# A change to a kernel

A Trainium2 kernel in raw Bass. Each change is traced through the code before it is run; then its result is given, and at the end why.

## The inputs

From the reference program:

~~~python
kernel_name = 'mk_gnn_preln_d4_gnn_r64_570b59'
~~~

The reference program's inputs, by name, type and shape:

~~~text
x: float32 [100000, 64]
src: int32 [25000]
dst: int32 [25000]
edge_attr_32: float32 [25000, 32]
L0_gnn_W_msg_w: float32 [64, 160]
L0_gnn_W_msg_b: float32 [64]
L0_gnn_W_w: float32 [128, 160]
L0_gnn_W_b: float32 [128]
L0_gnn_a: float32 [128, 1]
L1_gnn_fc_w: float32 [64, 64]
L1_gnn_fc_b: float32 [64]
L2_gnn_W1: float32 [64, 64]
L2_gnn_b1: float32 [64]
L2_gnn_W2: float32 [64, 64]
L2_gnn_b2: float32 [64]
L3_gnn_W1: float32 [64, 64]
L3_gnn_b1: float32 [64]
L3_gnn_W2: float32 [64, 64]
L3_gnn_b2: float32 [64]
~~~

## The kernel

This version passes the check below. Parts that the changes do not touch are left out, as marked.

~~~python
from contextlib import ExitStack
from functools import partial
import concourse.bass as bass
from concourse import mybir
from concourse.alu_op_type import AluOpType as ALU
F32 = mybir.dt.float32
F16 = mybir.dt.float16
I32 = mybir.dt.int32
U8 = mybir.dt.uint8
ACT = mybir.ActivationFunctionType
AX = mybir.AxisListType
P = 128
N = 100000
E = 25000
# ... lines 15 to 17 left out
TILES = 2 * HQ
HE = HQ * P
EPAD = TILES * P
# ... lines 21 to 23 left out
GP = 4
GROUPS = -(-HQ // GP)
W = GP * P
# ... lines 27 to 31 left out
HALF = LO // 2
# ... lines 33 to 37 left out
XRING = 4
FIRST = 4
# ... lines 40 to 47 stand in the diff
NORMS = "ABD"
INSIDE = "CEF"
TICKS = UNITS + 7
SHARE = dict(A=1.0, B=0.36, C=1.0, D=0.36, E=1.0, F=0.9)
GAP = dict(A=0, B=2, C=2, D=2, E=2, F=0)
# ... lines 53 to 56 left out
    for st, g in order:
# ... lines 58 to 65 left out
ORDER = [(st, g) for st in STAGES for g in range(GROUPS)]
TICKS_OF = node_ticks(ORDER)
# ... lines 68 to 77 left out
def need(eng, sem, value, cap=None):
    if isinstance(value, int):
        if value <= 0:
            return
        if cap is not None:
            value = min(value, cap)
    eng.wait_ge(sem, value)
def sems(nc, ctx, prefix, names):
    def made(name, keys):
        return {k: one(f"{prefix}_{name}{k}", ctx, nc) for k in keys}
    out = {}
    for name, _, ring in (n.partition(":") for n in names.split()):
        if ring == "n":
            out[name] = made(name, (1, 2, 3))
        elif ring:
            out[name] = made(name, range(int(ring)))
        else:
            out[name] = one(f"{prefix}_{name}", ctx, nc)
    return out
def one(name, ctx, nc):
    sem = nc.alloc_semaphore(name)
    ctx.phase_sems.append(sem)
    return sem
class Phase:
    def __init__(self, nc):
        self.nc, self.buffers, self.phase_sems = nc, ExitStack(), []
    def enter_context(self, buffer):
        return self.buffers.enter_context(buffer)
    def __enter__(self):
        return self
    def __exit__(self, kind, error, trace):
        if kind is None:
            self.nc.clear_and_free_semaphores(self.phase_sems)
            self.nc.all_engine_barrier()
        self.buffers.close()
def build(nc, A, out):
    with ExitStack() as top:
        def sb(name, shape, dt=F32, ctx=top):
            return ctx.enter_context(nc.sbuf_tensor(name, shape, dt))
        def dram(name, shape, dt=F32):
            return nc.dram_tensor(name, shape, dt).ap()
        bank = [top.enter_context(nc.psum_tensor(f"bank{i}", [P, 512], F32)) for i in range(8)]
        C = dict(
            ident=sb("ident", [P, P]), center=sb("center", [P, P]), mean=sb("mean", [P, P]),
            eps=sb("eps", [P, 1]), wconv=sb("wconv", [P, 4, P]), bias=sb("bias", [P, 4]),
# ... lines 123 to 130 left out
        D = dict(
            table=dram("node_table", (HI * LO, 2)),
            same=dram("same_rows", (2, HE), U8), so=dram("so_rows", (2, HE)), f2=dram("f2_rows", (2, HE)),
            att=dram("att_rows", (2, HE)), lx=dram("source_rows", (P, COLS)),
            slots=[dram(f"slot_rows{i}", (2 * P, COLS)) for i in range(5)],
# ... lines 136 to 141 stand in the diff
                wm_e=sb("wm_e", [F, P], F32, early), v_s=sb("v_s", [P, 2], F32, early),
                v_d=sb("v_d", [P, 2], F32, early), v_e=sb("v_e", [F, 2], F32, early), c0=sb("c0", [P, 1], F32, early),
# ... lines 144 to 155 left out
def index_phase(K, outer):
    nc, A, C, D, bank = K["nc"], K["A"], K["C"], K["D"], K["bank"]
    H = dict(
# ... lines 159 to 164 left out
    H["landed"] = sems(nc, held, "fr", f"xs_in:{XRING} xd_in:{XRING}")
    H["held"] = held.phase_sems
    with Phase(nc) as ctx:
        def sb(name, shape, dt=F32):
            return ctx.enter_context(nc.sbuf_tensor(name, shape, dt))
# ... lines 170 to 193 left out
        a_rep = sb("a_rep", [P, P])
        fcw = sb("fcw2", [F, 2, F])
# ... lines 196 to 202 stand in the diff
            def _(v):
                n = [0]
# ... lines 205 to 314 left out
                for o, at, rows_ in ((C["v_s"], 256, F), (C["v_d"], 257, F), (C["v_e"], 258, EF)):
                    for i in range(2):
                        part = slice(i * rows_, i * rows_ + rows_)
# ... lines 318 to 343 left out
            def _(sp):
                def load(dst_ap, src_ap, sem=s["weights"]):
# ... lines 346 to 395 left out
                for h in range(2):
                    load(D["same"][h:h + 1, :].rearrange("o (c k) -> (o c) k", k=256),
                         same8[64 * h:64 * h + ROWS, :], s["stored"])
                sp.wait_ge(s["v"], mark["factor"])
                for h in range(2):
                    load(D["f2"][h:h + 1, :].rearrange("o (c k) -> (o c) k", k=256),
                         inv2[64 * h:64 * h + ROWS, :], s["stored"])
# ... lines 403 to 408 stand in the diff
                def columns(i, a):
                    for j in range(2):
# ... lines 411 to 460 left out
def fetch_node_rows(eng, A, C, H, i, at=None):
# ... lines 462 to 465 left out
    index, sem = (C["dst"], H["landed"]["xd_in"][k]) if target else (C["src"], H["landed"]["xs_in"][k])
# ... lines 467 to 469 left out
def front_phase(K, H):
    nc, A, C, D, bank = K["nc"], K["A"], K["C"], K["D"], K["bank"]
    n = GROUPS
    R, RH, XR = 4, 16, XRING
    with Phase(nc) as ctx:
        ctx.phase_sems.extend(H["held"])
        def sb(name, shape, dt=F32):
            return ctx.enter_context(nc.sbuf_tensor(f"fr_{name}", shape, dt))
# ... lines 478 to 482 left out
        xin = H["xin"]
        cent, square, hh = sb("cent", [P, 2 * W]), sb("square", [P, 2 * W]), sb("hh", [P, 2, 2 * W])
        var, lnv, rstd = (sb(a, [P, 16]) for a in ("var", "lnv", "rstd"))
        h1T, hdT, eT = sb("h1T", [P, W]), sb("hdT", [P, W]), sb("eT", [F, W])
# ... lines 487 to 493 stand in the diff
        def w_of(g):
            return pairs_of(g) * P
        def tiles(g):
            return 2 * pairs_of(g)
        def rows3(a, g):
            return a[:, 0:2 * w_of(g)].rearrange("p (t f) -> p t f", f=F)
# ... lines 500 to 504 left out
        def landed(g):
            return 16 * sum(tiles(j) for j in range(g + 1) if j % XR == g % XR)
        def counts(g):
# ... lines 508 to 514 stand in the diff
                    k = g % 2
                    if g >= 2:
# ... lines 517 to 519 left out
                    at = EPAD - g * W - m * P
                    sp.dma_start(e[:, 0:m, 0, :], A["edge_attr_32"][g * W:g * W + m * P, :]
                                 .rearrange("(q p) f -> p q f", p=P)).then_inc(s["edges"][k], 16)
                    if g > 0:
                        sp.dma_start(e[:, 0:m, 1, :], A["edge_attr_32"][at:at + m * P, :]
                                     .rearrange("(q p) f -> p q f", p=P)).then_inc(s["edges"][k], 16)
                    else:
                        whole = (E - at) // P
                        sp.dma_start(e[:, 0:whole, 1, :], A["edge_attr_32"][at:at + whole * P, :]
                                     .rearrange("(q p) f -> p q f", p=P)).then_inc(s["edges"][k], 16)
                        sp.dma_start(e[0:E - at - whole * P, whole, 1, :], A["edge_attr_32"][at + whole * P:E, :]) \
                            .then_inc(s["edges"][k], 16)
                def keep_rows(g):
                    k, w = g % XR, w_of(g)
                    sp.wait_ge(s["xd_in"][k], landed(g))
                    sp.dma_start(of_group(D["res"][0], g), xin[:, k, w:2 * w]).then_inc(s["kxd"][k], 16)
                def keep_h(g):
                    sp.wait_ge(s["hh"], g + 1)
                    sp.dma_start(of_group(D["local"][0], g), hh[:, g % 2, 0:w_of(g)]).then_inc(s["kh"][g % 2], 16)
                    sp.wait_ge(s["x2"], g + 1)
# ... lines 540 to 548 left out
                sp.wait_ge(s["zeroed"], 1)
                load_edges(0)
                for t in range(n + 2):
# ... lines 552 to 557 left out
                    if t == last_count + 1:
                        sp.wait_ge(s["tabled"], 4)
                        sp.wait_ge(s["rooted"], 2)
                        sp.dma_start(D["table"].rearrange("(p m l) c -> p m l c", m=2, p=HI), tab[:, :, :, :]) \
                            .then_inc(s["stored"], 16)
                    if 0 <= t - 2 < n:
                        keep_logits(t - 2)
                for k in range(XR):
                    times = (n - k + XR - 1) // XR * 16
                    sp.wait_ge(s["kxd"][k], times)
                for k in range(2):
# ... lines 569 to 575 stand in the diff
                for i in range(EARLY, 2 * TILES):
                    g = i // (4 * GP)
                    if i % (4 * GP) == 0 and g >= XR:
                        gp.wait_ge(s["x2"], g - XR + 1)
                        gp.wait_ge(s["kxd"][g % XR], g // XR * 16)
                    fetch_node_rows(gp, A, C, H, i)
# ... lines 582 to 588 stand in the diff
                    k, kd = t % R, t % RH
                    pe.wait_ge(s["hot"], t + 1)
                    pe.wait_ge(s["hot_d"], 2 * t + 2)
                    for m in range(2):
                        part = slice(m * HALF, m * HALF + HALF)
# ... lines 594 to 599 left out
                    last.then_inc(s["counted"], 1)
                def turns(g):
                    k = g % 2
                    pe.wait_ge(s["edges"][k], 16 * (2 * (g // 2 + 1) + (1 if k == 0 else 0)))
# ... lines 604 to 653 left out
            def _(act):
                act.preload_act_table_set("natural_log_exp_and_others")
                def hot_d(t):
# ... lines 657 to 715 left out
            def _(v):
                def hot(t):
# ... lines 718 to 729 left out
                    v.tensor_reduce(mean[:, 0:2 * tiles(g)], rows3(x, g), AX.X, ALU.add).then_inc(s["mean"], 1)
# ... lines 731 to 739 left out
                def variance(g):
                    v.wait_ge(s["squared"], g + 1)
                    v.tensor_reduce(var[:, 0:2 * tiles(g)], rows3(square, g), AX.X, ALU.add).then_inc(s["var"], 1)
                def normalise(g):
# ... lines 744 to 754 left out
                    if g >= 2:
                        v.wait_ge(s["kx2"][k], g // 2 * 16)
                    v.tensor_tensor(x2[:, k, 0:w_of(g)], xin[:, g % XR, 0:w_of(g)], hh[:, k, 0:w_of(g)], ALU.add) \
                        .then_inc(s["x2"], 1)
                v.memset(edge[:, :, :], 0.0).then_inc(s["zeroed"], 1)
                for t in range(LEAD):
                    hot(t)
                for t in range(n + 1):
# ... lines 763 to 774 left out
                    if t == last_count:
                        v.wait_ge(s["counted"], TILES)
                        for m in range(2):
                            v.tensor_scalar(deg[:, m, :], bank[m][:, 0:HALF], 1.0, None, ALU.max).then_inc(s["tabled"], 1)
                        for m in range(2):
                            v.tensor_copy(tab[:, m, :, 0], bank[2 + m][:, 0:HALF]).then_inc(s["tabled"], 1)
def softmax_phase(K):
    nc, C, D, bank = K["nc"], K["C"], K["D"], K["bank"]
    with Phase(nc) as ctx:
        def sb(name, shape, dt=F32):
            return ctx.enter_context(nc.sbuf_tensor(f"sm_{name}", shape, dt))
        logit = sb("logit", [P, 256])
        seam, gap, peak, ends, top = (sb(a, [P, 256]) for a in ("seam", "gap", "peak", "ends", "top"))
        weight, total, share = sb("weight", [P, 256]), sb("total", [P, 256]), sb("share", [P, 256])
# ... lines 789 to 799 stand in the diff
                    n[0] += 1
                    ins.then_inc(s["v"], 1)
# ... lines 802 to 859 left out
            def _(pe):
                eye, one_ = C["ident"][0:KP, 0:KP], unit[0:1, 0:1]
                def row(name, a, at):
                    pe.wait_ge(s["v"], mark[name])
                    pe.matmul(bank[0][0:1, 0:KP], a[0:KP, at:at + 1], eye, start=True, stop=True).then_inc(s["pe"], 1)
# ... lines 865 to 875 left out
            def _(act):
                act.wait_ge(s["v"], mark["shifted"])
                act.activation(weight[0:KP, :], weight[0:KP, :], ACT.Exp).then_inc(s["act"], 1)
            @block.gpsimd
# ... lines 880 to 886 stand in the diff
                    sp.dma_start(C["same"][F * h:F * h + F, :], D["same"][h:h + 1, :].broadcast_to([F, HE])) \
                        .then_inc(s["stored"], 16)
                sp.wait_ge(s["v"], mark["att"])
                for h in range(2):
# ... lines 891 to 897 stand in the diff
        def sb(name, r, shape=W):
            return ctx.enter_context(K["nc"].sbuf_tensor(f"node_{name}", [P, r, shape], F32))
        self.x_in, self.x2, self.res, self.x3 = sb("x_in", 3), sb("x2", 2), sb("res", 2), sb("x3", 3)
# ... lines 901 to 907 stand in the diff
                      "squared:n var:n std:n rstd:n h:n conv1:n act:n conv2:n local_t:4 local_rows:4 mean1 cent1 x2_rows")
    def rows_of(self, a, u):
        first = node_first(u)
# ... lines 911 to 913 left out
def node_sync(K, nd, sp):
    s, n, D = nd.s, UNITS, K["D"]
# ... lines 916 to 923 left out
    def keep_local(kind, u):
        w = pairs_of(u) * P
        sp.wait_ge(s["local_rows"][kind], u + 1)
        sp.dma_start(D["local"][LOCAL_ROWS[kind]][:, u * W:u * W + w], nd.rows[:, kind, 0:w]) \
            .then_inc(s["stored"][kind], 16)
# ... lines 929 to 948 left out
def node_tensor(K, nd, pe):
    s, n, C, bank = nd.s, UNITS, K["C"], K["bank"]
# ... lines 951 to 962 left out
    def variance(i, u):
        pe.wait_ge(s["squared"][i], u + 1)
        pe.matmul(bank[4][:, :], C["mean"][:, :], nd.square[:, i - 1, :], start=True, stop=True) \
            .then_inc(s["var"][i], 1)
# ... lines 967 to 1052 left out
def node_scalar(K, nd, act):
    s, n, C, bank = nd.s, UNITS, K["C"], K["bank"]
# ... lines 1055 to 1074 left out
    def squares(i, u):
        act.wait_ge(s["centered"][i], u + 1)
        need(act, s["var"][i], u)
        act.activation(nd.square[:, i - 1, :], bank[i][:, :], ACT.Square).then_inc(s["squared"][i], 1)
# ... lines 1079 to 1136 left out
def node_vector(K, nd, v):
    s, n, C, bank = nd.s, UNITS, K["C"], K["bank"]
    def rows3(a):
        return a.rearrange("p (t f) -> p t f", f=F)
# ... lines 1141 to 1158 left out
    def tail(t):
# ... lines 1160 to 1164 left out
            v.tensor_tensor(nd.res[:, u % 2, :], nd.x2[:, u % 2, :], h, ALU.add).then_inc(s["res"], 1)
# ... lines 1166 to 1170 left out
            v.scalar_tensor_tensor(nd.x3[:, u % 3, :], bank[5][:, :], C["bias"][:, 1:2], nd.res[:, u % 2, :],
                                   ALU.add, ALU.add).then_inc(s["x3"], 1)
# ... lines 1173 to 1176 left out
            v.tensor_reduce(nd.var[:, 0, :], rows3(nd.square[:, 0, :]), AX.X, ALU.add).then_inc(s["var"][1], 1)
        if LOCALS <= t - 5 < n:
# ... lines 1179 to 1181 left out
            v.scalar_tensor_tensor(bank[1][:, :], bank[1][:, :], C["bias"][:, 3:4], nd.h[3][:, u % 2, :],
                                   ALU.add, ALU.add).then_inc(s["y"], 1)
# ... lines 1184 to 1186 left out
            v.scalar_tensor_tensor(nd.x4[:, u % 2, :], bank[1][:, :], 0.0, nd.x3[:, u % 3, :],
                                   ALU.max, ALU.add).then_inc(s["x4"], 1)
        if own_norm(t):
            i = norms_until(t)
            v.wait_ge(s["rstd"][1], i + 1)
# ... lines 1192 to 1197 left out
def main_phase(K):
    nc, A, C, D, bank = K["nc"], K["A"], K["C"], K["D"], K["bank"]
    R = 4
    with Phase(nc) as ctx:
        def sb(name, r, shape=W):
            return ctx.enter_context(nc.sbuf_tensor(f"mn_{name}", [P, r, shape], F32))
        nd = Nodes(K, ctx)
        ring, aux, rin = sb("ring", R), sb("aux", 2), sb("rin", 3)
# ... lines 1206 to 1213 stand in the diff
        vi = ctx.enter_context(nc.sbuf_tensor("mn_vi", [P, TILES], I32))
        wi = ctx.enter_context(nc.sbuf_tensor("mn_wi", [P, TILES], I32))
        carry = ctx.enter_context(nc.sbuf_tensor("mn_carry", [1, P], F32))
        final = ctx.enter_context(nc.sbuf_tensor("mn_final", [1, P], F32))
        unit = ctx.enter_context(nc.sbuf_tensor("mn_unit", [1, 1], F32))
        far_i = ctx.enter_context(nc.sbuf_tensor("mn_far_i", [1, TILES], I32))
        far = ctx.enter_context(nc.sbuf_tensor("mn_far", [1, TILES], F32))
        low = ctx.enter_context(nc.sbuf_tensor("mn_low", [1, HQ], F32))
# ... lines 1222 to 1229 stand in the diff
            return 2 * pairs_of(g)
        def rows3(a, g):
            return a[:, 0:w_of(g)].rearrange("p (t f) -> p t f", f=F)
        def of_group(a, g):
            return a[:, g * W:g * W + w_of(g)]
        def group3(a, g):
            return of_group(a, g).rearrange("p (t f) -> p t f", f=F)
        def wide(col, g, at=0):
# ... lines 1238 to 1243 stand in the diff
        order, ticks = ORDER, TICKS_OF
        late_looks = TILES - LOOK_FRONT - LOOK_SOFT
        mark = {}
        def at(st, g):
            return STAGES.index(st) * n + g
        def norm_at(st, g):
            return NORMS.index(st) * n + g
        def x_at(st, g):
            return "ABDF".index(st) * n + g
        def evicted(eng, st, g):
            if st in "CE":
                eng.wait_ge(s["row"], at(st, g) - n + 1)
            elif st == "B":
                eng.wait_ge(s["part"], g + 1)
            else:
                eng.wait_ge(s["x"], x_at(st, g) + 1)
        def gathers(i):
            return 16 * sum(tiles(j % n) for j in range(n, i + 1) if j % R == i % R)
        def fcol_uses(i):
# ... lines 1263 to 1269 stand in the diff
                    i = at(st, g)
                    k = i % R
                    w = w_of(g)
# ... lines 1273 to 1281 left out
                    else:
                        if st in "DF":
                            v.wait_ge(s["row"], i - 2 * n + 1)
# ... lines 1285 to 1318 left out
                    v.tensor_reduce(mean[:, 0, 0:tiles(g)], xin, AX.X, ALU.add).then_inc(s["mean"], 1)
# ... lines 1320 to 1322 left out
                def finish(st, g):
                    i = at(st, g)
                    w = w_of(g)
                    out = bank[7]
                    if st in "CE":
                        return
                    v.wait_ge(s["back"], i + 1)
                    r = x_at(st, g)
                    if st == "A":
                        v.wait_ge(s["res_in"][r % 3], 16 * (r // 3 + 1))
                        if g >= 3:
                            v.wait_ge(s["x_kept"][g % 3], 16 * (g // 3))
                        v.scalar_tensor_tensor(x[:, g % 3, 0:w], out[:, 0:w], 0.0, rin[:, r % 3, 0:w],
                                               ALU.max, ALU.add).then_inc(s["x"], 1)
                        v.wait_ge(s["x"], r + 1)
                        center(st, g, rows3(x[:, g % 3, :], g))
                        return
                    source = out
                    if st == "B":
                        v.tensor_tensor(rows3(part[:, 0, :], g), rows3(out, g), scale(C["fB"], g), ALU.mult) \
                            .then_inc(s["part"], 1)
                        v.wait_ge(s["part"], g + 1)
                        source = part[:, 0, :]
                    v.wait_ge(s["res_in"][r % 3], 16 * (r // 3 + 1))
                    if st in "BD":
                        k = norm_at(st, g) % 3
                        v.wait_ge(s["x_kept"][k], 16 * (norm_at(st, g) // 3))
                        v.tensor_tensor(x[:, k, 0:w], source[:, 0:w], rin[:, r % 3, 0:w], ALU.add).then_inc(s["x"], 1)
                        v.wait_ge(s["x"], r + 1)
                        center(st, g, rows3(x[:, k, :], g))
                        return
                    v.wait_ge(s["aux_in"][g % 2], 16 * (g // 2 + 1))
                    if g > 0:
                        v.wait_ge(s["row"], i - n)
                    v.tensor_tensor(part[:, 0, 0:w], out[:, 0:w], aux[:, g % 2, 0:w], ALU.add).then_inc(s["x"], 1)
                    v.wait_ge(s["x"], r + 1)
# ... lines 1359 to 1366 stand in the diff
                    w = w_of(g)
                    v.wait_ge(s["rstd"], i + 1)
                    if st == "D" or st == "A" and g >= 2:
                        v.wait_ge(s["h_kept"][at(st, g) % 2], 16 * h_uses(at(st, g), at(st, g) % 2))
                    hb = h[:, at(st, g) % 2, :]
                    v.scalar_tensor_tensor(rows3(hb, g), rows3(cent[:, i % 2, :], g), 0.0, wide(rstd[:, i % 2, :], g),
                                           ALU.max, ALU.mult).then_inc(s["h"], 1)
                    v.wait_ge(s["h"], i + 1)
# ... lines 1375 to 1382 stand in the diff
                    ins.then_inc(s["late"], 1)
                    v.wait_ge(s["late"], done[0])
                def answered():
                    asked[0] += 1
                    v.wait_ge(s["late_pe"], asked[0])
# ... lines 1388 to 1396 left out
                    mark["cover"] = done[0]
                def late():
# ... lines 1399 to 1407 stand in the diff
                        link(v.tensor_scalar(wi[:, c], vi[:, c], P - 1, None, ALU.bitwise_and))
                        link(v.tensor_copy(partn[:, 0, c], wi[:, c]))
# ... lines 1410 to 1446 left out
                for i, (st, g) in enumerate(order):
# ... lines 1448 to 1450 left out
                    if g > 0:
# ... lines 1452 to 1459 stand in the diff
                    if st in "BD" and g > 0:
                        normalise(st, g - 1)
                    if st == "A" and g > 1:
                        normalise(st, g - 2)
# ... lines 1464 to 1473 stand in the diff
                        if g == n - 1 or t > ticks[i][0]:
                            head(t)
                        tail(t)
            @block.sync
            def _(sp):
                def fill_kv(st, g):
                    i = at(st, g)
                    if st != "B":
                        if i >= 2 * n + 2:
                            sp.wait_ge(s["scaled"], i - 2 * n - 1)
# ... lines 1484 to 1492 left out
                    if i == n:
                        sp.wait_ge(s["so_kept"], 32)
                    sp.dma_start(kv[:, i % 2, 0:w_of(g)], of_group(D["so"], g)) \
                        .then_inc(s["kv_in"][i % 2], 16)
                def fill_late(st, g):
                    if st == "F":
                        sp.wait_ge(s["x"], x_at("F", g - 2) + 1 if g >= 2 else x_at("D", n - 1) + 1)
                        sp.dma_start(aux[:, g % 2, 0:w_of(g)], of_group(D["h3"], g)).then_inc(s["aux_in"][g % 2], 16)
                    if st in "ABDF":
                        r = x_at(st, g)
                        if r >= 3:
                            before = "ABDF"[(r - 3) // n], (r - 3) % n
                            if before[0] == "F":
                                sp.wait_ge(s["row"], at(*before) - n + 1)
# ... lines 1507 to 1510 left out
                            sp.wait_ge(s["x_kept"][last % 3], 16 * (last // 3 + 1))
# ... lines 1512 to 1517 stand in the diff
                        sp.dma_start(of_group(D["rows"][0], g), h[:, i % 2, 0:w_of(g)]) \
                            .then_inc(s["h_kept"][i % 2], 16)
                    elif st != "F":
# ... lines 1521 to 1526 stand in the diff
                            sp.wait_ge(s["x"], x_at(st, g) + 1)
                        else:
                            sp.wait_ge(s["res"], r + 1)
                        sp.dma_start(of_group(D["res"][NORMS.index(st) + 1], g), x[:, r % 3, 0:w_of(g)]) \
                            .then_inc(s["x_kept"][r % 3], 16)
                    if st == "D":
                        sp.dma_start(of_group(D["h3"], g), h[:, i % 2, 0:w_of(g)]) \
                            .then_inc(s["h_kept"][i % 2], 16)
# ... lines 1535 to 1540 left out
                for i, (st, g) in enumerate(order):
# ... lines 1542 to 1544 left out
                    if st == "A" and g < n - 2:
                        fill_kv(*order[i + 2])
                    elif st != "A" and g < n - 1:
# ... lines 1548 to 1554 stand in the diff
                            sp.wait_ge(s["h_kept"][0], 16 * h_uses(4 * n, 0))
                            sp.wait_ge(s["h_kept"][1], 16 * h_uses(4 * n, 1))
                        fill_late(*order[i + 1])
                    if g < n - 1:
# ... lines 1559 to 1565 stand in the diff
                                sp.dma_start(D["so"][half:half + 1, :].rearrange("o (c k) -> (o c) k", k=256),
                                             sums[64 * half:64 * half + ROWS, 0, :]).then_inc(s["so_kept"], 16)
                        if i + 1 < len(order):
                            fill_kv(*order[i + 1])
# ... lines 1570 to 1572 left out
                sp.wait_ge(s["sent"], 16 * TILES)
            @block.gpsimd
            def _(gp):
                bound_o = limit(gp, "out_limit", N)
                def fetch(st, g):
                    i = at(st, g)
                    k = i % R
                    if st == "B" and g == 0:
                        gp.wait_ge(s["late"], mark["addr"])
                        gp.wait_ge(s["h_kept"][0], 16 * h_uses(n, 0))
                        gp.wait_ge(s["h_kept"][1], 16 * h_uses(n, 1))
                    elif st == "B" and 2 * GP * (g + 1) > TILES - LOOK_LAST >= 2 * GP * g:
                        gp.wait_ge(s["late"], mark["all"])
                    elif g == 0:
                        gp.wait_ge(s["stored"], 16 * (i - n))
                        gp.wait_ge(nd.s["stored"][LOCAL_ROWS.index(STAGES.index(st) - 1)], 16 * LOCALS)
                    if i - R >= n:
                        gp.wait_ge(s["turned"], i - R - n + 1)
                    else:
                        gp.wait_ge(s["total"], i - R + 1)
                    for j in range(tiles(g)):
                        t = 2 * GP * g + j
                        gather_tile(gp, ring[:, k, j * F:j * F + F], flat(D["slots"][STAGES.index(st) - 1]),
                                    C["addr"][:, t:t + 1]).then_inc(s["fetched"][k], 16)
                def send(g):
                    gp.wait_ge(s["row"], at("F", g) - n + 1)
                    for j in range(tiles(g)):
                        t = 2 * GP * g + j
                        gp.indirect_dma_start(
                            out=K["out"], out_offset=bass.IndirectOffsetOnAxis(ap=C["scat"][:, t:t + 1], axis=0),
                            in_=keep[:, t * F:t * F + F], in_offset=None,
                            bounds_check=bound_o, oob_is_err=False).then_inc(s["sent"], 16)
                for j, t in enumerate(range(TILES - late_looks, TILES)):
# ... lines 1606 to 1612 stand in the diff
                clear = iter(CLEAR)
                upto = -1
                for g in range(n):
                    if g > upto:
# ... lines 1617 to 1620 left out
                        gp.sem_inc(s["open"], 1)
                        gp.wait_ge(s["open"], CLEAR.index(upto) + 1)
                    send(g)
            @block.tensor
            def _(pe):
                weights = dict(B=C["fc"][:, :], C=C["wconv"][:, 0, :], D=C["wconv"][:, 1, :], E=C["wconv"][:, 2, :],
                               F=C["wconv"][:, 3, :])
# ... lines 1628 to 1634 stand in the diff
                        last = pe.transpose(bank[6][:, c], ring[:, i % R, c], C["ident"][:, :])
                    last.then_inc(s["turned"], 1)
                def product(i, st, g):
                    w = w_of(g)
                    if st == "B":
                        pe.wait_ge(s["total"], i + 1)
# ... lines 1641 to 1643 left out
                        pe.matmul(bank[6][:, 0:w], weights[st], total[:, i % 2, 0:w], start=True, stop=False)
                        pe.matmul(bank[6][:, 0:w], C["brow"][:, :], kv[:, i % 2, 0:w], start=False, stop=True) \
# ... lines 1646 to 1652 stand in the diff
                        pe.wait_ge(s["total"], i + 1)
                        if g == n - 1:
                            pe.wait_ge(s["joined"], 2)
                        source = total[:, i % 2, :]
                    else:
                        pe.wait_ge(s["mixed"], i - n + 1)
# ... lines 1659 to 1664 left out
                    last.then_inc(s["back"], 1)
                def late():
                    eye = C["ident"][0:KP, 0:KP]
                    pe.wait_ge(s["late"], mark["osc"])
                    for j in range(2):
                        last = pe.transpose(bank[6][:, j * P:j * P + P], pad[:, j, :], C["ident"][:, :])
                    last.then_inc(s["late_pe"], 1)
                    pe.wait_ge(s["late"], mark["scan"])
                    pe.matmul(bank[6][0:1, 256:256 + KP], sums[0:KP, 0, 255:256], eye, start=True, stop=True) \
                        .then_inc(s["late_pe"], 1)
                    pe.wait_ge(s["late"], mark["carry"])
                    pe.matmul(bank[6][0:KP, 384:385], carry[0:1, 0:KP], unit[0:1, 0:1], start=True, stop=True) \
                        .then_inc(s["late_pe"], 1)
# ... lines 1678 to 1681 left out
                for i, (st, g) in enumerate(order):
# ... lines 1683 to 1706 left out
                    if st == "A" and g < n - 1 and not ticks[i]:
                        back(i, st, g)
            @block.scalar
            def _(act):
                act.preload_act_table_set("natural_log_exp_and_others")
# ... lines 1712 to 1725 stand in the diff
                    w, layer = w_of(g), "CDEF".find(st)
# ... lines 1727 to 1733 stand in the diff
                    act.wait_ge(s["back"], i + 1)
                    act.wait_ge(s["gs"], i + 1)
                    for j in range(tiles(g)):
                        t = 2 * GP * g + j
                        last = act.activation(keep[:, t * F:t * F + F], bank[7][:, j * F:j * F + F], ACT.Copy,
                                              scale=C["f2m"][:, t:t + 1])
                    last.then_inc(s["row"], 1)
                for i, (st, g) in enumerate(order):
                    if st == "A" and g > 0:
                        squares(norm_at(st, g - 1), g - 1)
                    if st in "CE" and g > 0:
                        own_rows(st, g - 1)
# ... lines 1746 to 1764 stand in the diff
                            begin(t)
                        rest(t, partial(mix, i, st, g) if inside and t == ticks[i][0] else None)
                for i in range(NODE_UNITS, NODE_UNITS + 4):
                    act.wait_ge(nd.s["stored"][i % 4], 16 * (LOCALS + i // 4))
                    act.activation(ended[0:1, i - NODE_UNITS:i - NODE_UNITS + 1], C["eps"][0:1, 0:1], ACT.Copy).then_inc(nd.s["out_rows"], 1)
# ... lines 1770 to 1772 left out
def kernel(**inputs):
# ... lines 1774 to 1779 left out
    for name in _INS:
        a = _np.ascontiguousarray(inputs[name])
        arrays[f"in_{name}_dram"] = a
        args[name] = nc.dram_tensor(f"in_{name}_dram", a.shape, _mybir.dt.from_np(a.dtype),
                                    kind="ExternalInput").ap()
# ... lines 1785 to 1788 left out
~~~

## The check

Each version is built for the chip and then run in the instruction-level simulator with its race detector on. The run must end, and the outputs must be finite and agree with the reference within bounds. A version can fail by a data race, a semaphore race, a deadlock, NaN or inf, wrong values, a read of memory that it has not written, or a refusal by the build. The simulator fills memory that was never written with NaN and refuses most reads of bytes that still belong to an earlier tile. The race detector takes semaphore waits and drains, with what follows from them, as order. Queue order serves between TensorE's matmuls and transposes, except in the row-tile case below; on another engine it does not order a compute instruction's write after an earlier compute instruction's read, whatever the distance. It also counts as data races, when nothing orders them, two engines on one PSUM bank and 32-partition quadrant, reads included; two matmuls from different row tiles of one tiling mode into one bank and quadrant; and two Pool instructions in which different Q7 cores both read or both write the same 16 partitions, the cores being counted from each operand's start partition. A wait on an engine's compute instruction covers its earlier compute instructions. Most reads of SBUF or PSUM bytes last written under another tensor's name are refused, padding included.

## Change 1, to the kernel above

~~~diff
--- before.py
+++ after.py
@@ -40,8 +40,8 @@
 EARLY = 32
 LOCALS = GROUPS
 UNITS = LOCALS + NODE_UNITS
-LOOK_FRONT = 15
-LOOK_SOFT = 14
+LOOK_FRONT = 16
+LOOK_SOFT = 17
 LOOK_LAST = 8
 LOOK_PACE = 8
 STAGES = "ABCDEF"
@@ -136,6 +136,9 @@
             res=[dram(f"res{i}", (P, COLS)) for i in range(4)], h3=dram("h3_rows", (P, COLS)))
         D.update(rows=[a[0:P, :] for a in D["slots"]], local=[a[P:2 * P, :] for a in D["slots"]])
         K = dict(nc=nc, A=A, out=out, bank=bank, C=C, D=D, sb=sb)
+        lookups = Phase(nc)
+        K["looks"] = sems(nc, lookups, "lk", "looked looked_last")
+        K["looks_held"] = lookups.phase_sems
         with ExitStack() as early:
             C.update(
                 wm_s=sb("wm_s", [P, P], F32, early), wm_d=sb("wm_d", [P, P], F32, early),
@@ -196,7 +199,7 @@
         half = sb("half", [P, 2])
         s = sems(nc, ctx, "ix", "first cleared named loaded weights pool v pe act stored spread")
         mark = {}
-        with nc.Block() as block:
+        with nc.Block(no_gpsimd_drain=True) as block:
             NE = 4 + 4 + 1
             NW = 8 + 8 + 2 + 2 + 12 + 2 + 2
             @block.vector
@@ -403,6 +406,8 @@
                 sp.wait_ge(s["stored"], 4 * 16)
                 load(D["f2"][0:1, HE - 1:HE], C["f2"][P - 1:P, TILES - 2:TILES - 1], s["spread"])
                 sp.wait_ge(s["spread"], 16)
+                sp.wait_ge(H["landed"]["xs_in"][0], 2 * GP * 16)
+                sp.wait_ge(H["landed"]["xd_in"][0], 2 * GP * 16)
             @block.tensor
             def _(pe):
                 unit = C["ident"][0:KP, 0:KP]
@@ -487,7 +492,7 @@
         x2 = sb("x2", [P, 2, W])
         mean, factor = (bank[5][:, 16 * i:16 * i + 16] for i in range(2))
         edge, logit = sb("edge", [P, 2, W // 2]), sb("logit", [2, 2, W])
-        s = sems(nc, ctx, "fr", "zeroed hot far hot_d counted tabled logged rooted stored looked kx2:2 kxd:4 kh:2 x2 edges:2 "
+        s = sems(nc, ctx, "fr", "zeroed hot far hot_d counted tabled logged rooted stored kx2:2 kxd:4 kh:2 x2 edges:2 "
                  "mean cent squared var lnv rstd factor hh h1_t hd_t e_t h1T hdT e0T e1T msg logits msg_out logit_out klog:2 "
                  "reach")
         s.update(H["landed"])
@@ -508,7 +513,7 @@
             first = LEAD + g * SHARED
             return range(first, min(first + SHARED // 2, TILES)), range(first + SHARED // 2, min(first + SHARED, TILES))
         last_count = -(-(TILES - LEAD) // SHARED) - 1
-        with nc.Block() as block:
+        with nc.Block(no_gpsimd_drain=True) as block:
             @block.sync
             def _(sp):
                 def load_edges(g):
@@ -569,7 +574,6 @@
                     sp.wait_ge(s["kh"][k], (n - k + 1) // 2 * 16)
                     sp.wait_ge(s["kx2"][k], (n - k + 1) // 2 * 16)
                     sp.wait_ge(s["klog"][k], (n - k + 1) // 2 * 32)
-                sp.wait_ge(s["looked"], 16 * LOOK_FRONT)
                 sp.wait_ge(s["reach"], 16)
             @block.gpsimd
             def _(gp):
@@ -582,7 +586,7 @@
                 gp.wait_ge(s["stored"], 16)
                 for t in range(LOOK_FRONT):
                     gather_tile(gp, C["found"][:, t, :], D["table"], C["look"][:, t:t + 1]) \
-                        .then_inc(s["looked"], 16)
+                        .then_inc(K["looks"]["looked"], 16)
             @block.tensor
             def _(pe):
                 def count(t):
@@ -789,11 +793,11 @@
         r_gap, r_cross, unit = sb("r_gap", [1, KP]), sb("r_cross", [1, 1]), sb("unit", [1, 1])
         carry, final, back = sb("carry", [1, P]), sb("final", [1, P]), sb("back", [1, P])
         col = sb("col", [P, 2])
-        s = sems(nc, ctx, "sm", "v pe act stored looked")
+        s = sems(nc, ctx, "sm", "v pe act stored")
         ask = [0]
         n = [0]
         mark = {}
-        with nc.Block() as block:
+        with nc.Block(no_gpsimd_drain=True) as block:
             @block.vector
             def _(v):
                 def link(ins):
@@ -880,7 +884,7 @@
             def _(gp):
                 for t in range(LOOK_FRONT, LOOK_FRONT + LOOK_SOFT):
                     gather_tile(gp, C["found"][:, t, :], D["table"], C["look"][:, t:t + 1]) \
-                        .then_inc(s["looked"], 16)
+                        .then_inc(K["looks"]["looked"], 16)
             @block.sync
             def _(sp):
                 for h in range(2):
@@ -891,7 +895,6 @@
                     sp.dma_start(D["att"][h:h + 1, :].rearrange("o (c k) -> (o c) k", k=256),
                                  share[64 * h:64 * h + ROWS, :]).then_inc(s["stored"], 16)
                 sp.wait_ge(s["stored"], 64)
-                sp.wait_ge(s["looked"], 16 * LOOK_SOFT)
 LOCAL_ROWS = (1, 3, 2, 4)
 class Nodes:
     def __init__(self, K, ctx):
@@ -901,7 +904,7 @@
         self.h1, self.cent = sb("h1", 1), sb("cent", 1)
         self.h = {2: sb("h2", 2), 3: sb("h3", 2)}
         self.act = {2: sb("act2", 1), 3: sb("act3", 1)}
-        self.y, self.x4, self.rows = sb("y", 1), sb("x4", 2), sb("rows", 4)
+        self.x4, self.rows = sb("x4", 2), sb("rows", 4)
         self.square, self.std = sb("square", 3), sb("std", 2)
         self.mean, self.var, self.lnv, self.rstd = (sb(a, 1, 8) for a in ("mean", "var", "lnv", "rstd"))
         self.s = sems(K["nc"], ctx, "node", "loaded:3 turned x2 res x3 y x4 outT out_rows stored:4 centered:n "
@@ -1206,8 +1209,8 @@
         scaled, fcol = sb("scaled", 1), sb("fcol", 2)
         kv = ctx.enter_context(nc.sbuf_tensor("mn_kv", [2, 2, W], F32))
         total, h = sb("total", 2), sb("h", 2)
-        mixed, cent, part, square, x = sb("mixed", 1), sb("cent", 2), sb("part", 1), sb("square", 1), sb("x", 3)
-        mean, var, lnv, rstd = (sb(a, r, 8) for a, r in (("mean", 1), ("var", 1), ("lnv", 1), ("rstd", 2)))
+        mixed, cent, part, square, x = sb("mixed", 1), sb("cent", 2), sb("part", 1), sb("square", 2), sb("x", 3)
+        mean, var, lnv, rstd = (sb(a, r, 8) for a, r in (("mean", 1), ("var", 2), ("lnv", 2), ("rstd", 2)))
         tmp = sb("tmp", 1, 2)
         pad, scales, sums = sb("pad", 2, P), sb("scales", 1, 256), sb("sums", 1, 256)
         val, none, partn, hi = (sb(a, 1, TILES) for a in ("val", "none", "partn", "hi"))
@@ -1222,8 +1225,10 @@
         high = ctx.enter_context(nc.sbuf_tensor("mn_high", [1, HQ], F32))
         ended = ctx.enter_context(nc.sbuf_tensor("mn_ended", [1, 4], F32))
         keep = C["keep"]
+        ctx.phase_sems.extend(K["looks_held"])
+        looks = K["looks"]
         s = sems(nc, ctx, "mn", "kv_in:2 aux_in:2 res_in:3 x_kept:3 fetched:4 gs turned total joined fcol_in:2 scaled product "
-                 "mixed back part x mean cent squared var lnv rstd h row res stored h_kept:2 sent looked looked_last late late_pe so_kept open")
+                 "mixed back part x mean cent squared var lnv rstd h row res stored h_kept:2 sent late late_pe so_kept open")
         def w_of(g):
             return pairs_of(g) * P
         def tiles(g):
@@ -1238,6 +1243,11 @@
             return col[:, at:at + tiles(g)].rearrange("p (t o) -> p t o", o=1).broadcast_to([P, tiles(g), F])
         def scale(col, g):
             return wide(col, g, 2 * GP * g)
+        def apart(i):
+            st, g = order[i]
+            return st in "CEF" and (g == n - 1 or not ticks[i])
+        def mixing(i):
+            return bank[4] if apart(i) else bank[6]
         def flat(a):
             return a.rearrange("p (t f) -> (p t) f", f=F)
         n = GROUPS
@@ -1263,7 +1273,7 @@
             return sum(1 for j in range(i + 1) if j % 2 == i % 2 and order[j][0] != "B")
         def h_uses(i, k):
             return sum(1 for j in range(i) if j % 2 == k and order[j][0] in "AD")
-        with nc.Block() as block:
+        with nc.Block(no_gpsimd_drain=True) as block:
             @block.vector
             def _(v):
                 def gather_sum(st, g):
@@ -1359,8 +1369,10 @@
                     v.scalar_tensor_tensor(of_group(keep, g), part[:, 0, 0:w], 0.0, rin[:, r % 3, 0:w],
                                            ALU.max, ALU.add).then_inc(s["row"], 1)
                 def variance(st, g):
-                    v.wait_ge(s["squared"], norm_at(st, g) + 1)
-                    v.tensor_reduce(var[:, 0, 0:tiles(g)], rows3(square[:, 0, :], g), AX.X, ALU.add) \
+                    i = norm_at(st, g)
+                    v.wait_ge(s["squared"], i + 1)
+                    need(v, s["lnv"], i - 1)
+                    v.tensor_reduce(var[:, i % 2, 0:tiles(g)], rows3(square[:, i % 2, :], g), AX.X, ALU.add) \
                         .then_inc(s["var"], 1)
                 def normalise(st, g):
                     i = norm_at(st, g)
@@ -1375,8 +1387,13 @@
                     if st in "BD":
                         v.tensor_tensor(group3(keep, g), rows3(hb, g), scale(C["f2m"], g), ALU.mult) \
                             .then_inc(s["row"], 1)
-                    if st != "D":
-                        v.tensor_tensor(x[:, i % 3, 0:w], x[:, i % 3, 0:w], hb[:, 0:w], ALU.add).then_inc(s["res"], 1)
+                    if st == "A" or st == "B" and g < n - 2:
+                        residual(st, g)
+                def residual(st, g):
+                    i = norm_at(st, g)
+                    w = w_of(g)
+                    v.tensor_tensor(x[:, i % 3, 0:w], x[:, i % 3, 0:w], h[:, at(st, g) % 2, 0:w], ALU.add) \
+                        .then_inc(s["res"], 1)
                 done, asked = [0], [0]
                 def link(ins):
                     done[0] += 1
@@ -1399,9 +1416,9 @@
                     for name, lo, hi_ in (("addr", 0, TILES - LOOK_LAST), ("all", TILES - LOOK_LAST, TILES)):
                         c = slice(lo, hi_)
                         if lo == 0:
-                            v.wait_ge(s["looked"], 16 * (late_looks - LOOK_LAST))
+                            v.wait_ge(looks["looked"], 16 * (TILES - LOOK_LAST))
                         else:
-                            v.wait_ge(s["looked_last"], 16 * LOOK_LAST)
+                            v.wait_ge(looks["looked_last"], 16 * LOOK_LAST)
                         link(v.tensor_copy(val[:, 0, c], C["found"][:, c, 0]))
                         link(v.scalar_tensor_tensor(none[:, 0, c], val[:, 0, c], 0.0, C["own"][:, c], ALU.is_equal, ALU.mult))
                         link(v.tensor_copy(vi[:, c], val[:, 0, c]))
@@ -1452,8 +1469,12 @@
                         finish(st, g - 1)
                     if g < n - 1:
                         gather_sum(st, g + 1)
+                    if st in "BD" and g == n - 1:
+                        finish(st, g)
                     if st in NORMS and g > 0:
                         variance(st, g - 1)
+                    if st in "BD" and g == n - 1:
+                        variance(st, g)
                     if g < n - 1:
                         for t in ticks[i][:1]:
                             head(t)
@@ -1464,10 +1485,15 @@
                     if g == n - 1:
                         if st == "A":
                             normalise(st, g - 1)
-                        finish(st, g)
+                        if st not in "BD":
+                            finish(st, g)
+                        if st == "A":
+                            variance(st, g)
                         if st in NORMS:
-                            variance(st, g)
                             normalise(st, g)
+                        if st == "B":
+                            residual(st, g - 1)
+                            residual(st, g)
                         if st == "A":
                             late()
                     for t in ticks[i]:
@@ -1512,6 +1538,9 @@
                         sp.dma_start(rin[:, r % 3, 0:w_of(g)], of_group(D["res"]["ABDF".index(st)], g)) \
                             .then_inc(s["res_in"][r % 3], 16)
                 def store(st, g):
+                    store_rows(st, g)
+                    store_rest(st, g)
+                def store_rows(st, g):
                     i = at(st, g)
                     if st == "A":
                         sp.wait_ge(s["h"], norm_at(st, g) + 1)
@@ -1521,6 +1550,8 @@
                         sp.wait_ge(s["row"], at(st, g) - n + 1)
                         sp.dma_start(of_group(D["rows"][STAGES.index(st)], g), of_group(keep, g)) \
                             .then_inc(s["stored"], 16)
+                def store_rest(st, g):
+                    i = at(st, g)
                     if st in NORMS:
                         r = norm_at(st, g)
                         if st == "D":
@@ -1548,7 +1579,12 @@
                         fill_kv(*order[i + 1])
                     if st == "A" and g > 1:
                         store(*order[i - 2])
-                    if g > 0 and (st != "A" or g == n - 1):
+                    if st in "BD" and g == n - 1:
+                        store_rows(*order[i - 1])
+                        store_rows(st, g)
+                        store_rest(*order[i - 1])
+                        store_rest(st, g)
+                    elif g > 0 and (st != "A" or g == n - 1):
                         store(*order[i - 1])
                     if i + 1 < len(order):
                         if order[i + 1] == ("F", 0):
@@ -1559,7 +1595,8 @@
                         for t in ticks[i]:
                             tick(t)
                     if g == n - 1:
-                        store(st, g)
+                        if st not in "BD":
+                            store(st, g)
                         if st == "A":
                             sp.wait_ge(s["late"], mark["so"])
                             for half in range(2):
@@ -1606,7 +1643,7 @@
                     if j % LOOK_PACE == 0 and j > 0:
                         gp.wait_ge(s["x"], j // LOOK_PACE)
                     gather_tile(gp, C["found"][:, t, :], D["table"], C["look"][:, t:t + 1]) \
-                        .then_inc(s["looked"] if t < TILES - LOOK_LAST else s["looked_last"], 16)
+                        .then_inc(looks["looked" if t < TILES - LOOK_LAST else "looked_last"], 16)
                 for st, g in order[n:]:
                     fetch(st, g)
                 gp.wait_ge(s["late"], mark["cover"])
@@ -1628,7 +1665,9 @@
                 first, second, third = node_tensor(K, nd, pe)
                 def turn_rows(i, g):
                     pe.wait_ge(s["gs"], i + 1)
-                    if i > n:
+                    if i > n and apart(i - 1):
+                        pe.wait_ge(s["total"], i)
+                    elif i > n:
                         pe.wait_ge(s["mixed"], i - n)
                     for j in range(pairs_of(g)):
                         c = slice(j * P, j * P + P)
@@ -1646,7 +1685,11 @@
                             .then_inc(s["product"], 1)
                         return
                     pe.wait_ge(s["scaled"], i - 2 * n + 1)
-                    pe.matmul(bank[6][:, 0:w], weights[st], scaled[:, 0, 0:w], start=True, stop=True) \
+                    if apart(i):
+                        need(pe, nd.s["std"][2], min(ticks[i].start - 2, UNITS))
+                        need(pe, nd.s["std"][3], min(ticks[i].start - 4, UNITS))
+                        pe.wait_ge(s["mixed"], i - n)
+                    pe.matmul(mixing(i)[:, 0:w], weights[st], scaled[:, 0, 0:w], start=True, stop=True) \
                         .then_inc(s["product"], 1)
                 def back(i, st, g):
                     if st == "A":
@@ -1712,14 +1755,15 @@
                 begin, rest = node_scalar(K, nd, act)
                 def squares(i, g):
                     act.wait_ge(s["cent"], i + 1)
-                    act.activation(square[:, 0, 0:w_of(g)], cent[:, i % 2, 0:w_of(g)], ACT.Square) \
+                    need(act, s["var"], i - 1)
+                    act.activation(square[:, i % 2, 0:w_of(g)], cent[:, i % 2, 0:w_of(g)], ACT.Square) \
                         .then_inc(s["squared"], 1)
                 def deviation(i, g):
                     act.wait_ge(s["var"], i + 1)
-                    act.activation(lnv[:, 0, 0:tiles(g)], var[:, 0, 0:tiles(g)], ACT.Ln, bias=C["eps"][:, 0:1],
+                    act.activation(lnv[:, i % 2, 0:tiles(g)], var[:, i % 2, 0:tiles(g)], ACT.Ln, bias=C["eps"][:, 0:1],
                                    scale=1.0 / F).then_inc(s["lnv"], 1)
                     act.wait_ge(s["lnv"], i + 1)
-                    act.activation(rstd[:, i % 2, 0:tiles(g)], lnv[:, 0, 0:tiles(g)], ACT.Exp, scale=-0.5) \
+                    act.activation(rstd[:, i % 2, 0:tiles(g)], lnv[:, i % 2, 0:tiles(g)], ACT.Exp, scale=-0.5) \
                         .then_inc(s["rstd"], 1)
                 def mix(i, st, g):
                     act.wait_ge(s["product"], i - n + 1)
@@ -1727,7 +1771,7 @@
                     if st == "B":
                         act.activation(mixed[:, 0, 0:w], bank[6][:, 0:w], ACT.Copy).then_inc(s["mixed"], 1)
                     else:
-                        act.activation(mixed[:, 0, 0:w], bank[6][:, 0:w], ACT.Relu if st in "CE" else ACT.Identity,
+                        act.activation(mixed[:, 0, 0:w], mixing(i)[:, 0:w], ACT.Relu if st in "CE" else ACT.Identity,
                                        bias=C["bias"][:, layer:layer + 1]).then_inc(s["mixed"], 1)
                 def own_rows(st, g):
                     i = at(st, g)
@@ -1746,19 +1790,23 @@
                     if g < n - 1:
                         for t in ticks[i][:1]:
                             begin(t)
-                    if st in "BD" and g > 0:
+                    if st in "BD" and 0 < g < n - 1:
                         squares(norm_at(st, g - 1), g - 1)
                     inside = st in INSIDE and g < n - 1 and len(ticks[i]) > 0
                     if st in "BD" and not inside:
                         mix(i, st, g)
+                    if st in "BD" and g == n - 1:
+                        squares(norm_at(st, g - 1), g - 1)
+                        squares(norm_at(st, g), g)
                     if st in NORMS and g > 0:
                         deviation(norm_at(st, g - 1), g - 1)
                     if st in "CEF" and not inside:
                         mix(i, st, g)
                     if st in "CE" and g == n - 1:
                         own_rows(st, g)
+                    if st == "A" and g == n - 1:
+                        squares(norm_at(st, g), g)
                     if st in NORMS and g == n - 1:
-                        squares(norm_at(st, g), g)
                         deviation(norm_at(st, g), g)
                     for t in ticks[i]:
                         if g == n - 1 or t > ticks[i][0]:
~~~

### Trace

1. Hunks in order.
- `LOOK_FRONT` 15→16, `LOOK_SOFT` 14→17.
- `looked`, `looked_last` move to `K["looks"]`, cleared only with main's semaphores.
- All four Blocks get `no_gpsimd_drain=True`.
- Index SP adds waits on `xs_in[0]`, `xd_in[0]` for `2 * GP * 16` = 128.
- Front and softmax drop their own `looked` and its SP wait; their gathers increment `K["looks"]["looked"]`.
- `nd.y` is dropped; main's `square`, `var`, `lnv` get 2 slots.
- `apart`, `mixing`: some C/E/F products go to `bank[4]`.
- Vector: `variance` waits on `lnv`; `residual` is split out; `late` waits `16 * (TILES - LOOK_LAST)`; last B/D group reordered.
- SP: `store` is split and reordered for the last B/D group.
- PE: new waits in `turn_rows` and `product`.
- ACT: `squares` waits on `var`; `mix` reads `mixing(i)`; reorder.

2. Sizes. E = 25000 gives 196 tiles, so TILES = 196, HQ = 98, n = GROUPS = 25, W = 512; group 24 has 2 pairs. `late_looks` = 196 − 16 − 17 = 163. SBUF in main: +2048 B `square`, −2048 B `y`, +64 B `var`/`lnv`. No printed line uses `nd.y`; `s["y"]` is a semaphore and stays.

3. `looked` count. Front 16, softmax 17, main t = 33..187 gives 155: 188 gathers = `TILES - LOOK_LAST`. The wait 3008 is the full total, so partial completions cannot meet it. `looked_last`: t = 188..195, 128, matches. `found` and `look` live in `C`, `table` in DRAM, so gathers in flight across barriers touch no freed buffer. `found` is read in `late` after that wait, and the clear comes after it too.

4. Is any gpsimd DMA in flight when its semaphore is cleared? Index: `landed` sits in `H["held"]`, cleared in front. The new waits: `landed(0)` = 16·8 = 128, so both are reachable once group 0 is fetched. EARLY = 32 fetches cover groups 0 and 1 (16 each); group 1 lands in `xin`, held in `H`, and `keep_rows(1)` waits `landed(1)`. Front: `keep_rows` waits each `xd_in` total, and the `x2` add reads the source rows. Main: `sp.wait_ge(s["sent"], 16 * TILES)` covers the scatters, `gathers(i)` the fetches. The index gpsimd DMAs are in lines left out.

5. Rings of `square`, `var`, `lnv`, with i = `norm_at` = 0..74. `squares(i)` overwrites the slot read by `variance(i−2)`: `need(act, s["var"], i - 1)` closes it. `variance(i)` overwrites the slot read by Ln(i−2): `need(v, s["lnv"], i - 1)`. Ln(i) overwrites `lnv` read by Exp(i−2): it waits var ≥ i+1, and on Vector `normalise(i−2)`, which waits rstd ≥ i−1, precedes `variance(i)` in B (normalise of 22 in trip 23, variance of 24 in trip 24). In A, `normalise(g−2)` runs in trip g and `variance(g)` in trip g+1 or, for g = 24, after `normalise(23)`.

6. Last B group (norm 48, 49). Vector: finish(23), finish(24), variance(48), variance(49), normalise(23), normalise(24), residual(23), residual(24). ACT: mix(24), squares(48), squares(49), deviation(48), deviation(49). finish(24) waits back ≥ 50, which needs mix(24); `mix` now precedes both `squares`, so no cycle there. finish(B,24) waits `x_kept[1]` ≥ 16·16: stores of norms 1, 4, …, 46, that is B21, issued by SP in trip 22 after res ≥ 47. For D24, norm 74, `x_kept[2]` ≥ 384 needs norm 71 = D21, equally earlier. `center` of 49 overwrites `cent[1]`, read by squares(47) and normalise(47), both covered in trip 23 by the rstd and `h` waits.

7. `res` order: A0..24 increment 1..25, B0..22 26..48, the deferred two 49 and 50; `store_rest` waits r+1 = 49, 50. `h` slots `at` 48 % 2 = 0 and 49 % 2 = 1 differ, so residual(23) reads its own h. `x` slots 0 and 1 differ. Each residual follows the self-wait `v.wait_ge(s["h"], i + 1)`.

8. SP reorder. `store_rows` waits row ≥ 24, 25 for B. In D, normalise(23) waits `h_kept[0]` for uses j < 98 and normalise(24) `h_kept[1]` for j < 99, i.e. D22 and earlier, stored in trip 23. The h3 store in `store_rest(D)` now relies on SP's earlier `row` wait, and `row` is incremented after `h` is written. `stored` keeps its total per stage.

9. `bank[6]` when `apart`. `turn_rows(i)` overwrites `bank[6]`. If i−1 is apart, `mix(i−1)` read `bank[4]`, and the remaining readers of `bank[6]` are Vector's `scan(i−1)`, closed by total ≥ i, and mix(i−2) if not apart; that one finished before turn_rows(i−1) through mixed ≥ i−1−n. Apart `product(i)` overwrites `bank[4]` read by mix(i−1): `pe.wait_ge(s["mixed"], i - n)` closes it, i − n ≥ 25.

10. `bank[4]` against the node pipeline. PE's node `variance(i, u)` writes `bank[4]`; ACT reads it for `std[2]`, `std[3]`. Direction one, apart product after a node read: the waits `std[2]` ≥ start − 2 and `std[3]` ≥ start − 4, capped at UNITS, negative values skipped by `need`. `GAP` and `TICKS = UNITS + 7` fit such offsets, but the tick layout (lines 53–65) and the node lag lines are left out.

11. Direction two: a node matmul into `bank[4]` after an apart product, while `mix(i)` still reads. For g = 24 the ticks of trip i follow the product; on Vector and ACT they run at the end of the trip (`if g == n - 1 ... begin(t)`), and on ACT `mix(i)` is issued before them since `inside` is false. Node `variance` waits `squared[i]` ≥ u+1, an ACT increment. If that square is issued in the same or a later tick, it comes after `mix(i)` and covers it, a wait covering earlier instructions. If it was issued a tick earlier, cover must come from PE's `back(i)`, whose line is `pe.wait_ge(s["mixed"], i - n + 1)`; where `back` stands against `first`, `second`, `third` is in lines 1683–1706, left out. For groups with empty `ticks[i]`, the next trip's tick has the same question. Among the C, E and F groups, `apart` excludes precisely those with ticks interleaved around `mix`.

12. Bank sharing: `bank[4]` is read by ACT alone in the printed lines and written by PE, so only the pairs in steps 9–11 arise. The matmul writes fp32 of at most 512 columns with `start=True`, which by the Trainium skill, "PSUM — Partial Sum Buffer", clears the bank's written-bits and overwrites, so the node variance left there does not add in.

13. Weighing. The printed lines show no certain fault: counts agree, rings close, and the reorder has no cycle. The riskiest new access is the apart matmul into `bank[4]`, closed by the `std[2]`, `std[3]` and `mixed ≥ i − n` waits, with the reverse direction resting on `back`'s `mixed` wait. A race there, or on an undrained index-phase DMA, remains possible. The forecast is a pass.

Verdict before the run: it passes the check (chance of passing: 62 in 100).

### Result

The version failed with a data race.

~~~text
RaceCondition: The current instruction's descriptors do not fit the descriptor ring beside those of the earlier Pool DMA of this queue below and of the DMAs since, and Pool is not ordered after that DMA's completion. The Pool microcode treats a DMA's ring slots as free once it has forgotten the DMA (popped its ring entry) and never checks how far the DMA engines have fetched, so it can overwrite descriptors they still need (on trn2: NRT_EXEC_HW_ERR_DMA_ABORT, NRT_EXEC_COMPLETED_WITH_ERR or NRT_TIMEOUT). It forgets DMAs with no wait at a dma_reset of any semaphore range (clear_and_free_semaphores emits one) and at an inc_swdge_sem sub or drop. At a drain(), an all-engine barrier or a Pool DMA that needs ring space it first waits for their semaphores, but Pool adds the increment of a skipped DMA (cond false, or out of bounds under skip_entire_dma) at once, which can satisfy that wait early
Earlier instruction:
I-1970 :  PL DMACopy out=[dt.float32@found_set:[[392, 128], [1, 2]]] in=[dt.float32@node_table_set:[[2, 100352], [1, 2]], dt.int32@look_i_set:[[196, 128], [1, 1]], R[Pool_last_index_1968]] queue=qPoolDynamic mode=Copy oob_is_err=True cce_op=AluOpType.bypass single_packet=False ant_dge_precooked=False  update:S[lk_looked]+=16
Current instruction:
I-15663 :  PL DMACopy out=[dt.float32@found_set+226:[[392, 128], [1, 2]]] in=[dt.float32@node_table_set:[[2, 100352], [1, 2]], dt.int32@look_i_set+113:[[196, 128], [1, 1]], R[Pool_last_index_15661]] queue=qPoolDynamic mode=Copy oob_is_err=True cce_op=AluOpType.bypass single_packet=False ant_dge_precooked=False  update:S[lk_looked]+=16
~~~

## Trying a fix

The earlier instruction is front's lookup t = 0 (`found_set` offset 0); the current one is t = 113 (offset 226, `look_i_set+113`), main's j = 80. Between their starts lie 16 front, 17 softmax and 80 main lookups, so t = 113 is the 114th. The change removed the SP waits on `looked` in front and softmax and set `no_gpsimd_drain=True`. Each `Phase` exit then calls `clear_and_free_semaphores`, whose reset makes Pool forget lookups that may still be in flight. Main's `LOOK_PACE` waits on `x` do not cover them. Pool must be ordered after the completion of all 33 before reusing their slots. One wait before main's first lookup keeps them in flight across both barriers, and no uncounted lookup can fill its count. The forgotten index fetches of group 1 are covered by front's `x2` ≥ 2 wait at fetch 80.

~~~diff
--- before.py
+++ after.py
@@ -1640,4 +1640,5 @@
                             in_=keep[:, t * F:t * F + F], in_offset=None,
                             bounds_check=bound_o, oob_is_err=False).then_inc(s["sent"], 16)
+                gp.wait_ge(looks["looked"], 16 * (LOOK_FRONT + LOOK_SOFT))
                 for j, t in enumerate(range(TILES - late_looks, TILES)):
                     if j % LOOK_PACE == 0 and j > 0:
~~~

The wait for 16 · 33 = 528 is the whole sum issued before main, and later increments follow it in Pool's order, so Pool is ordered after every forgotten lookup. Main's own lookups are not forgotten before its exit. Nothing the 33 lookups need comes after the wait, so no deadlock arises. The run stopped during main's stage A; the new `bank[4]` products and the reordered B and D ends were likely not reached and may hide a second race. Chance of passing: 77 in 100.

The patched version passed the check.

The run confirms that Pool's wait for 528 orders it after the 33 forgotten lookups; the patched version was not run on a chip. The patch cures the fault and keeps those lookups in flight across both barriers. It gives up the overlap of main's first lookups with them. SP waits before the front and softmax exits, as the index phase has them, should also serve, but were not run. That `x2` ≥ 2 covers all of group 1's fetches rests partly on left-out lines.

## Why change 1 failed

The rule comes from the message: a reset of any semaphore range makes Pool forget its in-flight DMAs without waiting. In the passing kernel the GpSimd drain at the end of each Block and SP's waits on `looked` came before that reset. `__exit__` clears before `all_engine_barrier()`, so the barrier no longer waits for a forgotten lookup.

The message names a DMA abort, a run completed with an error or a timeout on trn2. The Trainium skill, "DMA: Bandwidth & Descriptors", states that these rings are SBUF state written by GpSimd. Whether lookup 0 would still be unfetched that late on a chip is not run.

The trace in hindsight. Step 3 stopped short: "gathers in flight across barriers touch no freed buffer" and "the clear comes after it too" hold, but do not make the gathers safe. It checked the data buffers and the clear of `looked` alone, and left out what the front and softmax clears of other semaphores do to in-flight Pool DMAs.

Step 4 asked "Is any gpsimd DMA in flight when its semaphore is cleared?". The word "its" narrowed the question, and the step skipped the lookup gathers.

The printed code showed the gap. The index phase gained completion waits along with `no_gpsimd_drain=True`, while front and softmax lost theirs.

Step 13 suspected "an undrained index-phase DMA", which is the wrong phase. Its "The printed lines show no certain fault" is the false conclusion on which the forecast of a pass rested. The count of lookups in step 3 holds. The `bank[4]` accesses of steps 10 and 11 stand unchanged in the patched version, which passed.

To carry over. When a change drops the GpSimd drain or a completion wait so that Pool DMAs outlive a phase, list every `clear_and_free_semaphores` they cross, whichever semaphores it clears. Put a full completion wait on those DMAs or a GpSimd `drain()` before each clear, or have Pool ordered after their completion before it issues DMAs that can reuse their ring slots, as the patched version does ahead of main's first lookup.
